# A change to a kernel

A Trainium2 kernel in raw Bass. Each change is traced through the code before it is run; then its result is given, and at the end why.

## The inputs

From the reference program:

~~~python
kernel_name = 'mk_macaron_d4_jaxref_r8_1ab274'
~~~

The reference program's inputs, by name, type and shape:

~~~text
L0_attn_x: float32 [1, 2048, 128]
L0_attn_w_qkv: float32 [128, 384]
L0_attn_w_out: float32 [128, 128]
L0_attn_pos_bias: float32 [44, 16]
L0_attn_scale_embed: float32 [44, 8]
L0_attn_if_gain: float32 [16]
L0_ffn_w_gate: float32 [352, 128]
L0_ffn_w_up: float32 [352, 128]
L0_ffn_w_down: float32 [128, 352]
L1_attn_wq: float32 [128, 128]
L1_attn_bq: float32 [128]
L1_attn_wk: float32 [128, 128]
L1_attn_bk: float32 [128]
L1_attn_wv: float32 [128, 128]
L1_attn_bv: float32 [128]
L1_attn_wo: float32 [128, 128]
L1_attn_bo: float32 [128]
L1_ffn_wqkv: float32 [2, 128, 1536]
L1_ffn_q_scale: float32 [2, 64]
L1_ffn_k_scale: float32 [2, 64]
L1_ffn_wo: float32 [2, 512, 128]
L1_ffn_ln_g: float32 [2, 128]
L1_ffn_ln_b: float32 [2, 128]
L1_ffn_w1: float32 [2, 128, 682]
L1_ffn_b1: float32 [2, 682]
L1_ffn_w2: float32 [2, 341, 128]
L1_ffn_b2: float32 [2, 128]
L2_attn_Wq: float32 [128, 128]
L2_attn_bq: float32 [128]
L2_attn_Wk: float32 [128, 128]
L2_attn_bk: float32 [128]
L2_attn_Wv: float32 [128, 128]
L2_attn_bv: float32 [128]
L2_attn_Wo: float32 [128, 128]
L2_attn_bo: float32 [128]
L2_ffn_w_router: float32 [8, 128]
L2_ffn_w1: float32 [128, 2048]
L2_ffn_w2: float32 [2048, 128]
L3_attn_Wq: float32 [128, 128]
L3_attn_bq: float32 [128]
L3_attn_Wk: float32 [128, 128]
L3_attn_bk: float32 [128]
L3_attn_Wv: float32 [128, 128]
L3_attn_bv: float32 [128]
L3_attn_Wp: float32 [128, 128]
L3_attn_bp: float32 [128]
L3_attn_rel_bias_table: float32 [32, 16]
L3_ffn_Wr: float32 [128, 8]
L3_ffn_br: float32 [8]
L3_ffn_W1: float32 [8, 128, 512]
L3_ffn_b1: float32 [8, 512]
L3_ffn_W2: float32 [8, 512, 128]
L3_ffn_b2: float32 [8, 128]
~~~

## The kernel

This version passes the check below. Parts that the changes do not touch are left out, as marked.

~~~python
from contextlib import ExitStack
import numpy as np
import concourse.bass as bass
from concourse import mybir
ALU = mybir.AluOpType
ACT = mybir.ActivationFunctionType
AXX = mybir.AxisListType.X
F32 = mybir.dt.float32
BF16 = mybir.dt.bfloat16
I32 = mybir.dt.int32
N = 2048
NT = 16
# ... lines 13 to 15 left out
NEG = -1.0e30
# ... lines 17 to 19 left out
def const_arrays():
    f = np.float32
    c = {}
    ident = np.eye(128, dtype=f)
# ... lines 24 to 40 left out
    first = np.where((np.arange(128)[:, None] < 64) & (j < 64), f(NEG), band).astype(f)
# ... lines 42 to 56 left out
    eye = np.eye(8, dtype=f).reshape(1, 64)
# ... lines 58 to 61 left out
    copy = np.arange(128) // 8 % 4
# ... lines 63 to 78 left out
class Queue:
# ... lines 80 to 95 left out
    def now(self):
        return (self.sem, self.count) if self.count else None
    def tt(self, o, a, b, op, *w):
        return self.do(lambda e: e.tensor_tensor(o, a, b, op), *w)
    def ts(self, o, a, s1, s2, op0, op1, *w):
        if op1 is None:
            return self.do(lambda e: e.tensor_scalar(o, a, s1, None, op0), *w)
        return self.do(lambda e: e.tensor_scalar(o, a, s1, s2, op0, op1), *w)
    def stt(self, o, a, s, b, op0, op1, *w):
        return self.do(lambda e: e.scalar_tensor_tensor(o, a, s, b, op0, op1), *w)
    def red(self, o, a, op, *w, neg=None, mag=None):
        return self.do(lambda e: e.tensor_reduce(o, a, AXX, op, negate=neg, apply_absolute_value=mag), *w)
    def copy(self, o, a, *w):
        return self.do(lambda e: e.tensor_copy(o, a), *w)
    def act(self, o, a, f, *w, bias=0.0, scale=1.0, acc=None):
        return self.do(lambda e: e.activation(o, a, f, bias=bias, scale=scale, accum_out=acc), *w)
    def fill(self, o, v, *w):
        return self.do(lambda e: e.memset(o, v), *w)
    def recip(self, o, a, *w):
        return self.do(lambda e: e.reciprocal(o, a), *w)
    def mm(self, parts, *w):
        def fn(e):
            for o, l, r, a, z in parts:
                last = e.matmul(o, l, r, start=a, stop=z, skip_group_check=True)
            return last
        return self.do(fn, *w)
    def tr(self, parts, ident, *w):
# ... lines 123 to 138 left out
        self.t, self.size, self.at = t, size, 0
    def f32(self, *shape, parts=128):
        n = int(np.prod(shape))
        a = self.t[0:parts, self.at:self.at + n]
        self.at += n + (n & 1)
        assert self.at <= self.size, ("arena", self.at, self.size)
        return shaped(a, shape)
    def bf16(self, *shape, parts=128):
        n = int(np.prod(shape))
        m = (n + 1) // 2
        a = self.t[0:parts, self.at:self.at + m].bitcast(BF16)
        self.at += m + (m & 1)
        assert self.at <= self.size, ("arena", self.at, self.size)
        return shaped(a[:, 0:n], shape)
# ... lines 153 to 158 left out
def bc(a, shape, *at):
    for x in at:
        a = a.unsqueeze(x)
    return a.broadcast_to(list(shape))
class Prog:
    pass
def build(nc, I, out, scr):
    ctx = ExitStack()
    with ctx:
# ... lines 168 to 172 left out
        g.I, g.scr = I, scr
# ... lines 174 to 182 left out
        g.wr = Arena(sb("WR", 4200), 4200)
        g.ar = Arena(sb("AR", 41500), 41500)
        ps = ctx.enter_context(nc.psum_tensor("ps", [128, 4096], F32))
        g.ps = ps
        g.bank = [ps[:, 512 * b:512 * b + 512] for b in range(8)]
        g.free = [None] * 8
        g.early = {}
        g.near_bias = None
        V, A, G, P, S = (Queue(sem(n)) for n in ("s_dve", "s_act", "s_pool", "s_pe", "s_sp"))
        g.V, g.A, g.G, g.P, g.S = V, A, G, P, S
# ... lines 193 to 201 left out
        g.ident, g.anti, g.shift, g.carry = (g.C[:, 128 * i:128 * i + 128] for i in range(4))
# ... lines 203 to 240 left out
    g.free = [None] * 8
def statistics(g, src, c, *w):
    V, G = g.V, g.G
    ts = [V.do(lambda e, k=k: e.bn_stats(g.st[:, 4 * c + k, :], src[k]), *w) for k in range(4)]
    for k in range(4):
        t = V.do(lambda e, k=k: e.bn_aggr(g.mv[:, 4 * c + k, :], g.st[:, 4 * c + k, :]), ts[k])
    cols = slice(4 * c, 4 * c + 4)
# ... lines 248 to 267 left out
def turn(g, src, dst, ready, scale=None, bias=None, shifted=False, banks=(0, 1)):
    A, V, P = g.A, g.V, g.P
    out = []
    for c in range(4):
# ... lines 272 to 274 left out
        cols = slice(512 * c, 512 * c + 512)
# ... lines 276 to 287 left out
def quant_scale(g, src, ng, m, *w):
    V = g.V
# ... lines 290 to 292 left out
    ts = V.ts(s, s, -(2.0 ** 22) / 6.0, -(2.0 ** 22) * 1e-12, ALU.mult, ALU.min, t)
# ... lines 294 to 296 left out
    V = g.V
# ... lines 298 to 304 left out
    return g.A.act(m[2], m[0], ACT.Copy, t, scale=2.0 ** 22)
def l0_ffn(g):
    V, A, G, P, S = g.V, g.A, g.G, g.P, g.S
    ar = g.ar
    tn = None
    if not g.l0_ready:
        g.l0_ready = True
        g.wr.at = 0
        g.wgu = g.wr.f32(704)
        g.wdt = g.wr.f32(3, 128)
        W = ar.f32(1120)
        wq = W[:, 0:768].rearrange("p (a b) -> p a b", a=6)
        tz = V.fill(W[:, 0:768], 0.0)
# ... lines 318 to 326 left out
        t, ts = quant_scale(g, w3, 70, m, t)
# ... lines 328 to 350 left out
    def scale_x(c):
        t, ts = quant_scale(g, x4(c), 32, mx[c % 2], tn[4 * c:4 * c + 4])
# ... lines 353 to 357 left out
        g.free[b] = tT[c] = A.act(g.XT[:, 512 * c:512 * c + 512], g.bank[b], ACT.Copy, t)
# ... lines 359 to 364 left out
        g.free[b] = A.act(SG[:, i % 2, :], g.bank[b][:, 0:352], ACT.Silu, tg, sgfree[i % 2])
# ... lines 366 to 377 left out
        g.free[b] = ty[c, k] = A.act(HT[0:96, c % 2, k, 2, :], g.bank[b][0:96, 256:384], ACT.Copy, t)
# ... lines 379 to 386 left out
    def round_h(c, ready, pieces):
        a, b, cc, s, r = mh
        ci = cc.bitcast(I32)
        t, ts = ready
# ... lines 391 to 409 left out
    th = gate(*u[1])
    round_x(3, r[3])
    for c in range(4):
        t, ts = quant_scale(g, h3[c % 3], 88, mh, th)
# ... lines 414 to 429 left out
        if c < 3:
            u = [up(c + 1, k) for k in (2, 3)]
            gate(*u[0])
            th = gate(*u[1])
# ... lines 434 to 439 left out
def l0_attn(g):
    V, A, G, P, S = g.V, g.A, g.G, g.P, g.S
    ar = g.ar
    I = g.I
    W = ar.f32(512)
# ... lines 445 to 454 left out
    NPR, LS, LT = 12, 4, 8
# ... lines 456 to 472 left out
    tw = g.d_w.load(S, sel32, I["c_sel"])
    tz = G.fill(W2, 0.0)
# ... lines 475 to 493 left out
    g.free[2] = g.free[3] = [g.free[2], g.free[3]]
# ... lines 495 to 518 left out
        for gr in range(6):
# ... lines 520 to 576 left out
    def value_steps(c):
        pair = {}
        def spread(j):
            b = (5, 6, 0, 1)[j % (2 if c < 2 else 4)]
            t = P.mm([(g.bank[b], sel[:, j % 2, :], ET[:, c % 2, j // 2, :], True, True)], tet[c, j // 2],
                     g.free[b], tsel)
            s = j % NPR
            o = PAD + 512 * c - OFFS[j]
            pair[j] = V.tt(PV[s], g.bank[b], VT[:, o:o + 512], ALU.mult, t, pvf[s], tv, tq[:c + 1])
            g.free[b] = pair[j]
            if j == NJ - 1:
                etf[c % 2] = t
            if j % 2:
                pair[j] = G.tt(PV[s - 1], PV[s - 1], PV[s], ALU.add, pair[j], pair[j - 1])
                pvf[s] = pair[j]
# ... lines 592 to 625 left out
        self.all, self.by, self.token, self.bank = [], {}, {}, {}
        self.left = {b: [] for b in self.banks}
    def add(self, key, q, us, rank, emit, after, opens=0, closes=None, table=None):
# ... lines 629 to 634 left out
        done, free, table = {}, {}, {}
# ... lines 636 to 687 left out
def l1_ffn(g):
    V, A, G, P, S = g.V, g.A, g.G, g.P, g.S
    ar = g.ar
    I = g.I
# ... lines 692 to 695 left out
    XF = g.XN
    wts = []
    g.wr.at = 0
    for l in range(2):
        m = g.wr if l == 0 else ar
        wts.append(dict(WQ=m.f32(1536), WO=m.f32(4, 128), W1=m.f32(682), W2=m.f32(3, 128), B1=m.f32(6), LG=m.f32(2),
                        B2=m.f32(128), QS=m.f32(4, 64)))
# ... lines 703 to 717 left out
    KTA = ar.f32(4, 64 + 2048)
    RQ = ar.f32(4, 256)
    QK = ar.f32(3, 1024)
    T2 = ar.f32(2, 1024)
    SQ = ar.f32(2, 1024)
# ... lines 723 to 728 left out
    PB = ar.f32(3, 8, 128)
# ... lines 730 to 737 left out
    tz = [V.fill(g.XT[64:128, 0:1], 0.0), G.fill(KTA[:, :, 0:64], 0.0),
# ... lines 739 to 741 left out
    tok, bank = st.token, st.bank
# ... lines 743 to 752 left out
    def chunk_in(l, c):
        w4 = [("in", 4 * c + k) for k in range(4)] if l == 0 else [("final", 0, c)]
        own, over = (slice(512 * c, 512 * c + 512), slice(512 * c + 1, 512 * c + 513))
# ... lines 756 to 776 left out
    def project(l, i):
# ... lines 778 to 783 left out
        q3, t2, s2 = QK[:, n % 3, :], T2[:, n % 2, :], SQ[:, n % 2, :]
        def before(k, key):
            return [(key,) + divmod(n - k, 16)] if n >= k else []
        def mm(j):
            def f(w):
                return P.mm([(g.bank[bank["proj", l, i, j]], x, wts[l]["WQ"][:, 512 * j:512 * j + 512], True, True)], w)
            st.add(("proj", l, i, j), "pe", 0.87, rank + j, f, need, opens=2 if j < 2 else 1)
# ... lines 791 to 794 left out
        def rotate(j):
            def f(w):
                src = g.bank[bank["proj", l, i, j]].rearrange("p (h d) -> p h d", h=8)
                o1 = q3[:, 512 * j:512 * j + 512].rearrange("p (h d) -> p h d", h=8)
                o2 = t2[:, 512 * j:512 * j + 512].rearrange("p (h d) -> p h d", h=8)
                V.tt(o1, src, bc(r4[:, 2 * j, :], [128, 8, 64], 1), ALU.mult, w)
                V.tt(o2[:, :, 0:32], src[:, :, 32:64], bc(r4[:, 2 * j + 1, 0:32], [128, 8, 32], 1), ALU.mult)
                return V.tt(o2[:, :, 32:64], src[:, :, 0:32], bc(r4[:, 2 * j + 1, 32:64], [128, 8, 32], 1), ALU.mult)
# ... lines 803 to 805 left out
        def plus(j):
            a, b = q3[:, 512 * j:512 * j + 512], t2[:, 512 * j:512 * j + 512]
            st.add(("add", l, i, j), "pool", 1.2, rank + 20 + j, lambda w: G.tt(a, a, b, ALU.add, w), [("rot", l, i, j)])
        for j in (1, 0):
            mm(j)
# ... lines 811 to 817 left out
        def power(w):
            t = G.tt(r, r, g.half[:, :], ALU.pow, w, g.t_half)
            return G.ts(r, r, 1e12, None, ALU.min, None, t)
        st.add(("pow", l, i), "pool", 3.15, rank + 18, power, [("norm", l, i)])
        ko = q3[:, 512:1024].rearrange("p (h d) -> p h d", h=8)
        st.add(("unit", l, i), "pool", 1.05, rank + 25,
               lambda w: G.tt(ko, ko, bc(r[:, 8:16], [128, 8, 64], 2), ALU.mult, w), [("pow", l, i), ("add", l, i, 1)])
        mm(2)
        st.add(("v", l, i), "act", 0.6, rank + 30,
               lambda w: A.act(VS[:, n % 6, :], g.bank[bank["proj", l, i, 2]], ACT.Copy, w),
# ... lines 828 to 837 left out
    def turn_qk(l, i):
        n = tile(l, i)
        rank = 100 * n + 40
        def tr(key, o):
            def f(w):
                b = bank[key, l, i]
                return P.tr([(g.bank[b][:, 128 * k:128 * k + 128], QK[:, n % 3, o + 128 * k:o + 128 * k + 128])
                             for k in range(4)], g.ident, w)
            return f
        st.add(("turnq", l, i), "pe", 0.5, rank, tr("turnq", 0), [("add", l, i, 0)], opens=1)
        st.add(("qt", l, i), "act", 0.6, rank,
               lambda w: A.act(QT[:, n % 2, :, :].rearrange("p a b -> p (a b)"), g.bank[bank["turnq", l, i]], ACT.Copy, w),
               [("turnq", l, i)] + ([("scores",) + divmod(n - 2, 16)] if n >= 2 else []), closes=("turnq", l, i))
        st.add(("turnk", l, i), "pe", 0.5, rank, tr("turnk", 512), [("unit", l, i)], opens=1)
        st.add(("kt", l, i), "act", 0.6, rank,
               lambda w: A.act(KTA[:, :, 64 + 128 * i:192 + 128 * i],
                               g.bank[bank["turnk", l, i]].rearrange("p (a b) -> p a b", a=4), ACT.Copy, w),
               [("turnk", l, i)] + ([("scores", 0, k) for k in (i, i + 1) if k < 16] if l else []),
               closes=("turnk", l, i))
    def attend(l, i):
# ... lines 858 to 860 left out
        def scores(w):
            parts = []
            for b in (b0, b1):
                parts.append((g.bank[b].rearrange("p (s k) -> p s k", s=4), g.identb[:, :],
                              bc(band[:, 1 if i == 0 else 0, :], [128, 4, 128], 1), True, False))
# ... lines 866 to 872 left out
            return P.mm(parts, w)
# ... lines 874 to 884 left out
        def exps(k):
            def f(w):
                for s in range(4 * k, 4 * k + 4):
                    h = 2 * (s % 4) + s // 4
                    t = A.act(PB[:, n % 3, s, :], s8[:, s, :], ACT.Exp, w, scale=rn[:, n % 4, h:h + 1],
                              bias=nb[:, n % 2, s:s + 1], acc=rs[:, n % 3, s:s + 1])
# ... lines 891 to 894 left out
        def share(w):
            t = V.recip(rs[:, n % 3, :], rs[:, n % 3, :], w)
            return V.tt(PB[:, n % 3, :, :], PB[:, n % 3, :, :], bc(rs[:, n % 3, :], [128, 8, 128], 2), ALU.mult, t)
# ... lines 898 to 900 left out
        def turn_p(k):
            def f(w):
                b = bank["tp%d" % k, l, i]
                return P.tr([(g.bank[b][:, 128 * s:128 * s + 128], PB[:, n % 3, 4 * k + s, :]) for s in range(4)],
                            g.ident, w)
# ... lines 906 to 908 left out
            if k == 0:
                st.add(("pt0", l, i), "act", 0.6, rank + 6, lambda w: A.act(o, g.bank[bank["tp0", l, i]], ACT.Copy, w),
                       [("tp0", l, i)] + free, closes=("tp0", l, i))
            else:
                st.add(("pt1", l, i), "dve", 0.69, rank + 7, lambda w: V.copy(o, g.bank[bank["tp1", l, i]], w),
# ... lines 914 to 916 left out
        def values(w):
# ... lines 918 to 926 left out
            return P.mm(parts, w)
# ... lines 928 to 930 left out
        st.add(("ot", l, i), "act", 0.6, rank + 9,
               lambda w: A.act(OT[:, n % 2, :, :].rearrange("p a b -> p (a b)"), g.bank[bank["values", l, i]], ACT.Copy, w),
               [("values", l, i)] + ([("out",) + divmod(n - 2, 16)] if n >= 2 else []), closes=("values", l, i))
        st.add(("out", l, i), "pe", 0.95, rank + 9,
               lambda w: P.mm([(g.bank[bank["out", l, i]][:, 0:128], OT[:, n % 2, k, :], wts[l]["WO"][:, k, :],
# ... lines 936 to 939 left out
    def feed(l, c):
        m = 4 * l + c
        rank = 100 * tile(l, 4 * c + 3) + 70
        own = XF[:, 4 * c:4 * c + 4, :]
# ... lines 944 to 947 left out
        st.add(("last", l, c), "pool", 0.25, rank, lambda w: G.copy(XC[:, c, :], XF[:, 4 * c + 3, 64:128], w),
               got + ([("shift", 0, c + 1)] if l and c < 3 else []))
        st.add(("half", l, c), "pool", 0.65, rank, lambda w: G.copy(h2[:, :, 0:64], own[:, :, 0:64], w),
               got + before(2, "th"))
        def shift(w):
            o = g.bank[bank["shift", l, c]][:, 0:256].rearrange("p (a b) -> p a b", b=64)
            parts = [(o, g.shift, own[:, :, 64:128], True, False),
                     (o[:, 1:4, :], g.carry, own[:, 0:3, 64:128], False, c == 0)]
            if c:
                parts.append((o[:, 0, :], g.carry, XC[:, c - 1, :], False, True))
            return P.mm(parts, w)
        st.add(("shift", l, c), "pe", 1.0, rank, shift, got + ([("last", l, c - 1)] if c else []), opens=1)
        st.add(("moved", l, c), "act", 0.4, rank,
               lambda w: A.act(h2[:, :, 64:128], g.bank[bank["shift", l, c]][:, 0:256].rearrange("p (a b) -> p a b", b=64),
                               ACT.Copy, w), [("shift", l, c)] + before(2, "th"), closes=("shift", l, c))
        st.add(("bias", l, c), "pool", 1.05, rank + 3,
               lambda w: G.tt(own, own, bc(wts[l]["B2"], [128, 4, 128], 1), ALU.add, w),
               [("shift", l, c), ("last", l, c), ("half", l, c), ("w", l)])
        cols = slice(4 * c, 4 * c + 4)
        def stats(w):
            ts = [V.do(lambda e, k=k: e.bn_stats(g.st[:, 4 * c + k, :], h2[:, k, :]), w) for k in range(4)]
            for k in range(4):
                t = V.do(lambda e, k=k: e.bn_aggr(g.mv[:, 4 * c + k, :], g.st[:, 4 * c + k, :]), ts[k])
            return V.ts(g.rs[:, cols], g.mv[:, cols, 1], 1e-5, None, ALU.add, None, t)
        st.add(("stats", l, c), "dve", 2.0, rank + 1, stats, [("half", l, c), ("moved", l, c)])
        st.add(("rstd", l, c), "pool", 0.8, rank + 1,
               lambda w: G.tt(g.rs[:, cols], g.rs[:, cols], g.half[:, cols], ALU.pow, w, g.t_half), [("stats", l, c)])
        four = [h2[:, k, :] for k in range(4)]
        st.add(("center", l, c), "dve", 1.05, rank + 2, lambda w: center(g, four, four, c, w)[-1], [("rstd", l, c)])
        def th(w):
            b = bank["th", l, c]
            return P.tr([(g.bank[b][:, 128 * k:128 * k + 128], h2[:, k, :]) for k in range(4)], g.ident, w)
        st.add(("th", l, c), "pe", 0.5, rank + 3, th, [("center", l, c)], opens=1)
        rh = XH[:, m % 2, :]
        st.add(("xh", l, c), "act", 0.75, rank + 3,
               lambda w: A.act(rh, g.bank[bank["th", l, c]], ACT.Identity, w, scale=wts[l]["LG"][:, 0:1],
                               bias=wts[l]["LG"][:, 1:2]),
               [("th", l, c), ("w", l)] + (before(2, "up0") + before(2, "up1") + before(2, "up2")), closes=("th", l, c))
        def size(k):
            return min(128, 341 - 128 * k)
        def gate(k):
            def f(w):
                o = 341 + 128 * k
                return P.mm([(g.bank[bank["gate%d" % k, l, c]][0:size(k), :], wts[l]["W1"][:, o:o + size(k)], rh,
                              True, True)], w)
            st.add(("gate%d" % k, l, c), "pe", 0.87, rank + 4, f, [("xh", l, c)], opens=1)
        def gelu(k):
            r = size(k)
            st.add(("gelu%d" % k, l, c), "act", 0.65, rank + 4,
                   lambda w: A.act(GS[0:r, k, :], g.bank[bank["gate%d" % k, l, c]][0:r, :], ACT.Gelu, w,
                                   bias=wts[l]["B1"][0:r, 3 + k:4 + k]),
                   [("gate%d" % x, l, c) for x in range(3)] + before(1, "mul%d" % k), closes=("gate%d" % k, l, c),
                   table="gelu")
        def up(k):
            r = size(k)
            def f(w):
                return P.mm([(g.bank[bank["up%d" % k, l, c]][0:r, :], wts[l]["W1"][:, 128 * k:128 * k + r], rh,
                              True, True)], w)
            st.add(("up%d" % k, l, c), "pe", 0.87, rank + 5, f, [("xh", l, c)], opens=1)
            st.add(("mul%d" % k, l, c), "dve", 0.69, rank + 5,
                   lambda w: V.stt(HT[0:r, m % 2, k, :], g.bank[bank["up%d" % k, l, c]][0:r, :],
# ... lines 1009 to 1016 left out
        def down(w):
# ... lines 1018 to 1023 left out
            return P.mm(parts, w)
        st.add(("down", l, c), "pe", 2.7, rank + 6, down, [("mul%d" % k, l, c) for k in range(3)], opens=1)
        xs = own.rearrange("p a b -> p (a b)")
        def final(w):
            return V.tt(xs, g.bank[bank["down", l, c]], xs, ALU.add, w)
        st.add(("final", l, c), "dve", 0.7, rank + 7, final, [("down", l, c), ("bias", l, c)], closes=("down", l, c))
        if l == 1:
            def join(w):
                x4 = g.X[:, 4 * c:4 * c + 4, :]
                t = V.stt(x4, own, 0.5, x4, ALU.mult, ALU.add, w)
                settled(g, c, t)
                return t
            st.add(("join", l, c), "dve", 2.8, rank + 8, join, [("final", l, c)])
    for l in range(2):
        for c in range(4):
            chunk_in(l, c)
            for i in range(4 * c, 4 * c + 4):
                tables(l, i)
                project(l, i)
                turn_qk(l, i)
                attend(l, i)
            feed(l, c)
    for k in given:
        st.add(k, "none", 0.0, -1000, lambda w, k=k: tok[k], [])
    st.emit()
def attn8(g, pre, names, scale, causal):
    V, A, G, P, S = g.V, g.A, g.G, g.P, g.S
    ar = g.ar
    I = g.I
    W = ar.f32(6 if causal else 4, 128)
    bqk = ar.f32(4 if causal else 2)
    bvb = ar.f32(2, 128)
    MK = ar.f32(4)
    trot = []
    def load_rotation(c):
        cols = slice(512 * c, 512 * c + 512)
        trot.append((g.d_r, g.d_h, g.d_b, g.d_scr)[c].load(S, ROT[:, :, cols], I["c_rot8"][:, :, cols]))
    if causal:
        g.wr.at = 0
        ROT = g.wr.f32(2, 2048)
        load_rotation(0)
    for k in range(len(names)):
        g.d_w.load(S, W[:, k, :], I[pre + names[k]])
    g.d_w.load(S, bqk, I[pre + "bqk"])
    g.d_w.load(S, MK, I["c_rep"])
    tw = g.d_w.load(S, bvb, I[pre + "bvo"])
    if causal:
        for c in range(1, 4):
# ... lines 1072 to 1082 stand in the diff
    MX = ar.f32(2, 4, 4, 4)
    MN = ar.f32(2, 4, 128)
    OT = ar.f32(2, 512)
    RD = ar.f32(2, 4, 4)
    thb = None
    if causal:
        BF, BN, thb = g.near_bias
        NB = ar.f32(2, 2, 256)
# ... lines 1091 to 1105 stand in the diff
    trc = {}
    def compact(c, k):
# ... lines 1108 to 1144 stand in the diff
        t = P.mm([(g.bank[b][:, 0:128], g.XT[:, 128 * i:128 * i + 128], W[:, 2, :], True, True)], g.free[b], tT[i // 4])
# ... lines 1146 to 1166 stand in the diff
    mxf, mnf, otf = ([None] * 2 for _ in range(3))
    pbf = [None] * 4
    tm, te, tot, tmx = {}, {}, {}, {}
    ring = [0]
    def spare():
        b = 5 + ring[0] % 3
        ring[0] += 1
        return b
    def keys_of(n, st):
        return 128 * (4 * stages[n][1] + st + 1) if causal else N
    def low(n, kt):
        return max(0, 128 * (kt - 4 * stages[n][1])) if causal else 0
    def max_pair(n, half, st, kc):
        gr, qc = stages[n]
        s, i = gr % slots, 4 * qc + st
        w = min(512, keys_of(n, st) - 512 * kc)
        near = causal and 128 * (i + 1) > 512 * kc and 512 * kc + w > 128 * (i - 1)
        need(tsp, (gr, qc, 0))
        need(tsp, (gr, kc, 1))
        out = []
        for h in (2 * half, 2 * half + 1):
            b = spare()
            t = P.mm([(g.bank[b][:, 0:w], MQK[32 * h:32 * h + 32, 0, s, 128 * i:128 * i + 128],
                       MQK[32 * h:32 * h + 32, 1, s, 512 * kc:512 * kc + w], True, True)],
                     g.free[b], tsp[gr, qc, 0], tsp[gr, kc, 1])
            o = 384 + 512 * kc - 128 * (i - 1)
            bias = BN[:, 4 * gr + h, o:o + w] if near else None
            out.append((n, h, st, kc, w, b, bias, t))
        return out
    def max_reduce(units):
        for n, h, st, kc, w, b, bias, t in units:
            o = MX[:, n % 2, h, st, kc:kc + 1]
            if bias is None:
                g.free[b] = V.red(o, g.bank[b][:, 0:w], ALU.max, t, mxf[n % 2])
            else:
                x = h % 2
                g.free[b] = jf[x] = V.do(lambda e, x=x, b=b, w=w, bias=bias, o=o: e.tensor_tensor_reduce(
                    junk[:, x, 0:w], g.bank[b][:, 0:w], bias, 1.0, NEG, ALU.add, ALU.max, o), t, mxf[n % 2], thb, jf[x])
    def max_close(n):
        q, nk = n % 2, (stages[n][1] + 1 if causal else 4)
        o = MN[:, q, :, 8:128:32].rearrange("p i h -> p h i")
        tmx[n] = mxf[q] = V.red(o, MX[:, q, :, :, 0:nk], ALU.max, V.now(), mnf[q], tmn, neg=True)
    def max_rows(n):
        gr, qc = stages[n]
        q, s, b = n % 2, gr % slots, spare()
        mnf[q] = P.tr([(g.bank[b][:, 128 * i:128 * i + 128], MN[:, q, i, :]) for i in range(4)], g.ident, tmx[n], g.free[b])
        x = QK[:, 0, s, 512 * qc:512 * qc + 512]
        g.free[b] = tm[n] = V.tt(x, x, g.bank[b], ALU.add, mnf[q], tsp[gr, qc, 0])
    def score_pair(n, kt, u):
        gr, qc = stages[n]
        s, lo, b = gr % slots, low(n, kt), 2 * u
        parts = []
        for k in range(2):
            h = 2 * u + k
            parts.append((g.bank[b + k][:, lo:512], QK[32 * h:32 * h + 32, 1, s, 128 * kt:128 * kt + 128],
                          QK[32 * h:32 * h + 32, 0, s, 512 * qc + lo:512 * qc + 512], True, True))
        return P.mm(parts, g.free[b], g.free[b + 1], tm[n], tsp[gr, kt // 4, 1])
    def near_cols(n, kt):
        qc = stages[n][1]
        a, z = max(128 * kt, 512 * qc), min(128 * kt + 256, 512 * qc + 512)
        return (a, z) if causal and z > a else None
    def bias_by_adding(n, kt, t):
        gr, qc = stages[n]
# ... lines 1230 to 1232 left out
    def exp_near(n, kt, t):
        gr, qc = stages[n]
# ... lines 1235 to 1238 left out
        dst = PB[:, x, :].rearrange("p (a b) -> p a b", a=2)
        lo, hi = a - 512 * qc, z - 512 * qc
        nb = NB[:, y, :, 0:w]
        tc = A.act(nb, src[:, :, lo:hi], ACT.Copy, t, nbf[y])
        free = [tc]
        tp = G.tt(nb, nb, BF[:, 4 * gr:4 * gr + 2, a - 128 * kt:z - 128 * kt], ALU.add, tc, thb)
        if hi < 512:
            free.append(A.act(dst[:, :, hi:512], src[:, :, hi:512], ACT.Exp, t, pbf[x], scale=scale))
        g.free[0] = g.free[1] = free
        def last():
            te[n, kt, 0] = nbf[y] = A.act(dst[:, :, lo:hi], nb, ACT.Exp, tp, pbf[x], scale=scale)
        return last
    def exp_pair(n, kt, u, t):
        b, x, lo = 2 * u, (2 * kt + u) % 4, low(n, kt)
        src = g.ps[:, 512 * b:512 * b + 1024].rearrange("p (a b) -> p a b", a=2)[:, :, lo:512]
        dst = PB[:, x, :].rearrange("p (a b) -> p a b", a=2)[:, :, lo:512]
        te[n, kt, u] = g.free[b] = g.free[b + 1] = A.act(dst, src, ACT.Exp, t, pbf[x], thb, scale=scale)
    def value_step(n, kt):
        gr, lo = stages[n][0], low(n, kt)
        x = 2 * kt % 4
        need(tvv, kt)
        parts = [(g.bank[O][32 * h:32 * h + 32, lo:512], VF[:, 144 * kt + 9 * (4 * gr + h):144 * kt + 9 * (4 * gr + h) + 32],
                  PB[:, x + h // 2, 512 * (h % 2) + lo:512 * (h % 2) + 512], kt == 0, kt == last_kt[n])
                 for h in range(4)]
        t = P.mm(parts, te[n, kt, 0], te[n, kt, 1], g.free[O] if kt == 0 else None, tvv[kt], tov)
        pbf[x] = pbf[x + 1] = t
        if kt == last_kt[n]:
            q = n % 2
            if n % 4 == 3:
                skf[gr % slots] = t
            g.free[O] = tot[n] = A.act(OT[:, q, :], g.bank[O], ACT.Copy, t, otf[q])
    def finish(n):
        gr, qc = stages[n]
        q, b = n % 2, spare()
        t = P.tr([(g.bank[b][:, 128 * k:128 * k + 128], OT[:, q, 128 * k:128 * k + 128]) for k in range(4)],
                 g.ident, tot[n], g.free[b])
# ... lines 1275 to 1277 left out
        g.free[b] = V.tt(AO[:, 4 * qc:4 * qc + 4, 32 * gr:32 * gr + 32].rearrange("p i (h d) -> p i h d", h=4),
                         v[:, :, :, 0:8], bc(RD[:, q, :, :], [128, 4, 4, 8], 3), ALU.mult, t)
    steps = [(n, kt) for n in range(16) for kt in range(last_kt[n] + 1)]
    area = [(512 - low(n, kt)) / 512.0 for n, kt in steps]
    if causal:
        area = [0.15 + 0.85 * x + (0.35 if near_cols(n, kt) else 0.0) for (n, kt), x in zip(steps, area)]
    begin, at = {}, 0.0
    for (n, kt), a in zip(steps, area):
        begin.setdefault(n, at)
        at += a
# ... lines 1288 to 1295 left out
    rate = min(1.0, full[15] / begin[15]) if causal else 1.0
# ... lines 1297 to 1307 left out
    def next_pairs(half, limit, most):
        out = []
        while done[half] < len(units) and upto[done[half]] <= limit and len(out) < most:
            n, st, kc = units[done[half]]
            out += [(n, half, st, kc)]
            done[half] += 1
        return out
    def closed():
        k = min(done)
        n = units[k][0] if k < len(units) else 16
        while len(tmx) < n:
            rows_due.append(len(tmx))
            max_close(len(tmx))
    def step_products(n, kt, goal):
        pairs = [next_pairs(half, goal, 3) for half in (1, 0)]
        order = [p[i] for i in range(3) for p in pairs if i < len(p)]
        near = near_cols(n, kt)
        need(tsp, (stages[n][0], kt // 4, 1))
        if order:
            max_reduce(max_pair(*order.pop(0)))
        t0 = score_pair(n, kt, 0)
        t1 = score_pair(n, kt, 1)
        if near:
            t1 = bias_by_adding(n, kt, t1)
            last = exp_near(n, kt, t0)
        else:
            exp_pair(n, kt, 0, t0)
        exp_pair(n, kt, 1, t1)
        if near:
            last()
        for x in order:
            max_reduce(max_pair(*x))
    V.fill(g.bank[O], 0.0, g.free[O])
    g.free[O] = V.now()
    for c in range(5):
        if c < 4:
            for k in (1, 0):
# ... lines 1345 to 1353 stand in the diff
        background.extend(value_rows(i) for i in range(8, 16))
        background.extend(spread_step(1, c, 0) for c in (3, 2, 1, 0))
# ... lines 1356 to 1371 stand in the diff
            max_rows(rows_due.pop(0))
# ... lines 1373 to 1383 stand in the diff
        if fin_due:
            finish(fin_due.pop(0))
        elif background:
            background.pop(0)()
        if j >= 1:
            pn, pk = steps[j - 1]
            value_step(pn, pk)
            if pk == last_kt[pn]:
                fin_due.append(pn)
                if slots == 2 and pn % 4 == 3 and stages[pn][0] + 2 < 4:
                    up = (0, 1, 2, 3) if stages[pn][0] % 2 == 0 else (3, 2, 1, 0)
                    background.extend(spread_step(stages[pn][0] + 2, c, k) for c in up for k in (1, 0))
        p += area[j]
    value_step(*steps[-1])
    if fin_due:
        finish(fin_due.pop(0))
    finish(15)
    tao = [V.now()] * NT
    tb = G.tt(g.X, g.X, bc(bvb[:, 1, :], [128, NT, 128], 1), ALU.add, tw, tn)
    tT = turn(g, AO, g.XT, tao)
    for c in range(4):
        b = 2 + c % 2
        t = P.mm([(g.bank[b][:, 128 * k:128 * k + 128], g.XT[:, 512 * c + 128 * k:512 * c + 128 * k + 128], W[:, 3, :],
                   True, True) for k in range(4)], tT[c], g.free[b])
        xs = g.X[:, 4 * c:4 * c + 4, :].rearrange("p a b -> p (a b)")
        g.free[b] = V.tt(xs, g.bank[b], xs, ALU.add, t, tb)
        settled(g, c, g.free[b])
def l1_attn(g):
    attn8(g, "L1a_", ("wq", "wk", "wv", "wo"), 0.25, False)
def l3_attn(g):
    attn8(g, "L3a_", ("wq", "wk", "wv", "wo", "wqr", "wkr"), 8.0 ** -0.5, True)
def l2_attn(g):
    V, A, G, P, S = g.V, g.A, g.G, g.P, g.S
    ar = g.ar
    I = g.I
    W = ar.f32(4, 128)
    bq = ar.f32(2)
# ... lines 1421 to 1426 left out
    tw = g.d_w.load(S, sc, I["c_sc"])
    QT = ar.f32(2048)
    KV = ar.f32(2, 256)
    VO = ar.f32(NT, 130)
# ... lines 1431 to 1436 left out
    to = G.fill(VO[:, :, 128:130], 1.0)
    tq = []
    for c in range(4):
        b = 2 + c % 2
        t = P.mm([(g.bank[b], W[:, 0, :], g.XT[:, 512 * c:512 * c + 512], True, True)], tT[c], g.free[b], tw)
        g.free[b] = A.act(QT[:, 512 * c:512 * c + 512], g.bank[b], ACT.Relu, t, bias=bq[:, 0:1])
# ... lines 1443 to 1445 left out
    for i in range(NT):
        b = 4 + i % 2
        t = P.mm([(g.bank[b][:, 0:256], g.XT[:, 128 * i:128 * i + 128],
                   W[:, 1:3, :].rearrange("p a b -> p (a b)"), True, True)], g.free[b], tT[i // 4])
        t1 = V.tt(KV[:, i % 2, 0:128], g.bank[b][:, 0:128], bb[:, 0, :], ALU.add, t, kvf[i % 2])
        t2 = V.tt(VO[:, i, 0:128], g.bank[b][:, 128:256], bb[:, 1, :], ALU.add)
        g.free[b] = t2
        for k in range(2):
            t = V.ts(KS[:, i, k, :], KV[:, i % 2, 0:128], 0.0, sc[:, i, k:k + 1], ALU.max, ALU.mult, t1)
        kvf[i % 2] = t
        tk += [t, t2]
    for k in range(2):
        t = P.mm([(g.bank[6 + k][:, 0:129], KS[:, i, k, :], VO[:, i, 0:129], i == 0, i == NT - 1) for i in range(NT)],
                 g.free[6 + k], tk, to)
        V.tt(R4[:, k, 0:128], g.bank[6 + k][:, 0:128], g.blk8, ALU.mult, t)
        g.free[6 + k] = tr4 = V.ts(R4[:, k, 128:144], g.blk, g.bank[6 + k][:, 128:129], None, ALU.mult, None)
    tf = [None, None]
    tao = []
    for i in range(NT):
        b = 2 + i % 2
        q = i % 2
        t = P.mm([(g.bank[b][:, 0:288], QT[:, 128 * i:128 * i + 128], R4.rearrange("p a b -> p (a b)"), True, True)],
                 g.free[b], tq, tr4)
        t = V.ts(T1[:, q, :], g.bank[b][:, 0:144], sc[:, i, 0:1], None, ALU.mult, None, t, tf[q])
        t = V.stt(T3[:, q, :], g.bank[b][:, 144:288], sc[:, i, 1:2], T1[:, q, :], ALU.mult, ALU.add, t)
        g.free[b] = t
        t = V.ts(T3[:, q, 128:144], T3[:, q, 128:144], 1e-4, None, ALU.max, None, t)
        t = V.recip(T3[:, q, 128:144], T3[:, q, 128:144], t)
        t = V.tt(g.XN[:, i, :].rearrange("p (h d) -> p h d", h=16), T3[:, q, 0:128].rearrange("p (h d) -> p h d", h=16),
                 bc(T3[:, q, 128:144], [128, 16, 8], 2), ALU.mult, t, tT)
        tf[q] = t
        tao.append(t)
    tb = G.tt(g.X, g.X, bc(bb[:, 2, :], [128, NT, 128], 1), ALU.add, tn, tw)
    g.P.wait(tk)
    tT = turn(g, g.XN, g.XT, tao)
    for c in range(4):
        b = 4 + c % 2
        t = P.mm([(g.bank[b][:, 128 * k:128 * k + 128], g.XT[:, 512 * c + 128 * k:512 * c + 128 * k + 128], W[:, 3, :],
                   True, True) for k in range(4)], tT[c], g.free[b])
        xs = g.X[:, 4 * c:4 * c + 4, :].rearrange("p a b -> p (a b)")
        g.free[b] = V.tt(xs, g.bank[b], xs, ALU.add, t, tb)
        settled(g, c, g.free[b])
def near_bias(g):
    V, A, G, P, S = g.V, g.A, g.G, g.P, g.S
    top = Arena(g.ar.t, 41500)
    top.at = 41500 - 9216 - 10240
# ... lines 1492 to 1494 left out
    BN = top.bf16(16, 640)
    g.wr.at = 0
    xn = g.wr.f32(1552)
    HR = g.wr.bf16(16, 256)
    antib = g.wr.bf16(128)
# ... lines 1500 to 1504 left out
    def rest():
        t0 = P.mm([(g.bank[6][0:16, 0:384], tab, hot[:, 0:384], True, True)], t, g.free[6])
        t1 = P.mm([(g.bank[7][0:16, 0:384], tab, hot[:, 384:768], True, True)], g.free[7])
        t0 = V.tt(neg[:, 0:384], neg[:, 0:384], g.bank[6][0:16, 0:384], ALU.add, t0)
        t1 = V.tt(neg[:, 384:768], neg[:, 384:768], g.bank[7][0:16, 0:384], ALU.add, t1)
        g.free[6], g.free[7] = t0, t1
        tn = g.d_scr.load(S, g.scr["bias"], neg, t0, t1)
        S.wait(tn)
        src = g.scr["bias"]
# ... lines 1514 to 1519 left out
        made.append(G.copy(antib, g.anti))
        made.append(G.fill(BN[:, :, 0:384], 0.0))
        made.append(G.copy(HR, HB, tl))
        tl = G.copy(HP[:, 0], HB, load_bias(1, made[2]))
        tl = G.tt(HB, HB, HP[:, 0], ALU.subtract, tl)
        tl = G.copy(HP[:, 1], HB, tl)
        made.append(G.tt(HP[:, 2], HB, HP[:, 1], ALU.subtract, tl))
    def table_step(k, b):
        if k < 8:
            t = P.mm([(g.bank[b], antib, HR[:, 2 * k:2 * k + 2, :], True, True)], g.free[b], made)
            o = BN[:, 2 * k:2 * k + 2, 384:640]
        else:
            j = 2 * (k - 8)
            t = P.mm([(g.bank[b], antib, HP[:, m, j:j + 2, :], m == 0, m == 2) for m in range(3)], g.free[b], made)
            o = BF[:, j:j + 2, :]
        g.free[b] = A.act(o, g.bank[b].rearrange("p (a b) -> p a b", a=2), ACT.Copy, t)
# ... lines 1536 to 1538 left out
def moe(g, nf, top2):
    V, A, G, P, S = g.V, g.A, g.G, g.P, g.S
    ar = g.ar
    I = g.I
# ... lines 1543 to 1547 left out
    LT = ar.f32(2, 8, 8)
    g.d_w.load(S, WR, I[pre + "wr"])
    g.d_w.load(S, BR, I[pre + "br"]) if not top2 else None
    tw = g.d_w.load(S, LT, I["c_lt"])
    if not top2:
# ... lines 1553 to 1556 left out
        tw = g.d_w.load(S, B2, I[pre + "b2"])
# ... lines 1558 to 1567 left out
    BE = ar.f32(NT, 64)
    TM = ar.f32(NT, 64)
    tn = normalize(g, g.X, g.XN)
    hf, nup, txs = {}, [0], [None] * NT
    def ups(e, c, *w):
        th = []
        for m1 in range(nf):
            b = nup[0] % 4
            nup[0] += 1
            t = P.mm([(g.bank[b], W1[:, e, 128 * m1:128 * m1 + 128], g.XT[:, 512 * c:512 * c + 512], True, True)],
# ... lines 1578 to 1581 left out
            elif m1 % 2 or e == 0:
                t = A.act(o, g.bank[b], ACT.Relu, t, hf.get((m1, c)), tw, bias=B1[:, e, m1:m1 + 1])
            else:
                t = V.ts(o, g.bank[b], B1[:, e, m1:m1 + 1], 0.0, ALU.add, ALU.max, t, hf.get((m1, c)))
            g.free[b] = t
            th.append(t)
        return e, c, th
    def turn_in(c):
        b = 4 + c % 2
        t = P.tr([(g.bank[b][:, 128 * k:128 * k + 128], g.XN[:, 4 * c + k, :]) for k in range(4)],
                 g.ident, g.free[b], tn[4 * c:4 * c + 4])
        g.free[b] = A.act(g.XT[:, 512 * c:512 * c + 512], g.bank[b], ACT.Copy, t)
        return g.free[b]
    def logits():
        return P.mm([(g.bank[6][:, 8 * i:8 * i + 8], g.XT[:, 128 * i:128 * i + 128], WR, True, True) for i in range(NT)],
                    tT, tw, g.free[6])
    tT = [turn_in(0), turn_in(1)]
    first = ups(0, 0, tT[0])
# ... lines 1600 to 1602 left out
    if top2:
        t = V.copy(L, lg, t)
    else:
        t = V.tt(L, lg, bc(BR, [128, NT, 8], 1), ALU.add, t, tw)
    g.free[6] = t
    s8, s88 = [128, NT, 8], [128, NT, 8, 8]
    t = V.red(m, L, ALU.max, t)
    t = V.tt(L, L, bc(m, s8, 2), ALU.subtract, t)
# ... lines 1611 to 1613 left out
    t = V.tt(L, L, bc(m, s8, 2), ALU.mult, t)
    be = BE.rearrange("p i (e j) -> p i e j", e=8)
    tm = TM.rearrange("p i (e j) -> p i e j", e=8)
    pe, pj = bc(L, s88, 3), bc(L, s88, 2)
    last = t
    for i in range(NT):
        t = V.tt(be[:, i], pj[:, i], pe[:, i], ALU.is_gt, last)
        t2 = V.tt(tm[:, i], pj[:, i], pe[:, i], ALU.is_equal)
    t = V.tt(TM, TM, bc(LT[:, 0, :, :].rearrange("p a b -> p (a b)"), [128, NT, 64], 1), ALU.mult, t2, tw)
    t = V.tt(BE, BE, TM, ALU.add, t)
    tr = V.red(L2.rearrange("p i e -> p (i e)"), BE.rearrange("p i (e j) -> p (i e) j", e=8), ALU.add, t)
    if top2:
        t = V.stt(L2, L2, 1.5, L, ALU.is_lt, ALU.mult, tr)
        t = V.red(m, L2, ALU.add, t)
        t = V.recip(m, m, t)
        t = V.ts(m, m, 0.5, None, ALU.mult, None, t)
        tg = V.tt(L2, L2, bc(m, s8, 2), ALU.mult, t)
    else:
        t = V.tt(BE, BE, bc(LT[:, 1, :, :].rearrange("p a b -> p (a b)"), [128, NT, 64], 1), ALU.add, tr)
        for i in range(NT):
            t2 = V.tt(tm[:, i], be[:, i], pj[:, i], ALU.mult, t)
        t2 = V.red(BE[:, :, 0:8], TM.rearrange("p i (e j) -> p i e j", e=8), ALU.add, t2, t)
        t3 = V.ts(BE[:, :, 8:16], L2, 0.5, None, ALU.is_lt, None, t)
        t = V.ts(BE[:, :, 0:8], BE[:, :, 0:8], 0.8, None, ALU.is_lt, None, t2)
        t = V.tt(BE[:, :, 0:8], BE[:, :, 0:8], BE[:, :, 8:16], ALU.max, t, t3)
        t = V.tt(L2, BE[:, :, 0:8], L, ALU.mult, t)
        tg = V.ts(L2, L2, 0.5, None, ALU.mult, None, t)
    if bias_steps:
        bias_steps[0]()
    def gate_bias(c):
        b = 4 + c % 2
        t = P.tr([(g.bank[b][0:8, 128 * k:128 * k + 128], L2[:, 4 * c + k, :]) for k in range(4)], g.ident, tg, g.free[b])
        t = g.free[b] = A.act(GT[:, 512 * c:512 * c + 512], g.bank[b][0:8, :], ACT.Copy, t)
        return c, t
    def gate_add(c, t):
        b = 6 + c % 2
        t = P.mm([(g.bank[b][:, 128 * k:128 * k + 128], GT[:, 512 * c + 128 * k:512 * c + 128 * k + 128], B2,
                   True, True) for k in range(4)], t, tw, g.free[b])
        xs = g.X[:, 4 * c:4 * c + 4, :].rearrange("p a b -> p (a b)")
        g.free[b] = V.tt(xs, g.bank[b], xs, ALU.add, t, txs[4 * c:4 * c + 4])
        txs[4 * c:4 * c + 4] = [g.free[b]] * 4
    todo, gates = [first], []
# ... lines 1656 to 1668 left out
def moe_down(g, what, HT, W2, L2, nf, hf, tg, txs):
    e, c, th = what
# ... lines 1671 to 1683 left out
    g.free[b] = txs[4 * c + 3]
# ... lines 1685 to 1714 left out
    for pre, src, names, tr in (("L1a_", "L1_attn_", ("wq", "wk", "wv", "wo"), True),
                                ("L3a_", "L3_attn_", ("Wq", "Wk", "Wv", "Wp"), False),
                                ("L2a_", "L2_attn_", ("Wq", "Wk", "Wv", "Wo"), True)):
# ... lines 1718 to 1743 left out
def program(nc, arrays):
    named, I = {}, {}
    for name, v in arrays.items():
        named["in_" + name] = v
        I[name] = nc.dram_tensor("in_" + name, v.shape, mybir.dt.from_np(v.dtype), kind="ExternalInput").ap()
    out = nc.dram_tensor("out_0", (128, NT, 128), F32, kind="ExternalOutput").ap()
    scr = {"parts": nc.dram_tensor("scr_parts", (2, 3, 128, 2048), BF16, kind="Internal").ap(),
           "bias": nc.dram_tensor("scr_bias", (16, 768), F32, kind="Internal").ap()}
# ... lines 1752 to 1761 left out
~~~

## The check

Each version is built for the chip and then run in the instruction-level simulator with its race detector on. The run must end, and the outputs must be finite and agree with the reference within bounds. A version can fail by a data race, a semaphore race, a deadlock, NaN or inf, wrong values, a read of memory that it has not written, or a refusal by the build. The simulator fills memory that was never written with NaN and refuses most reads of bytes that still belong to an earlier tile.

## Change 1, to the kernel above

~~~diff
--- before.py
+++ after.py
@@ -1072,11 +1072,14 @@
             load_rotation(c)
     slots = 2 if causal else 4
     RC = ar.f32(2, 2048)
-    REP = ar.f32(4, 128)
+    EYE = ar.f32(32)
+    ONE = ar.f32(128)
+    PART = ar.bf16(2, 2, 128)
+    if not causal:
+        g.wr.at = 0
+    HL = (ar if causal else g.wr).bf16(2, 2, 2048)
     QK = ar.f32(2, slots, 2048)
     MQK = ar.bf16(2, slots, 2048)
-    HI = ar.bf16(3, 512)
-    RAW = ar.f32(3, 512)
     VF = ar.f32(NT * 144 + 24)
     VV = VF[:, 0:NT * 144].rearrange("p (a b c) -> p a b c", a=NT, b=16)
     AO = g.XN
@@ -1091,15 +1094,22 @@
         nbf, nnb = [None, None], [0]
         junk = ar.bf16(2, 512)
         jf = [None, None]
-        F2 = ar.f32(2, 512)
         f2f = [None, None]
     PB = ar.f32(4, 1024)
+    F2 = PB[:, 0, :].rearrange("p (a b) -> p a b", a=2)
     assert not causal or ar.at <= 41500 - 9216
     tmn = G.fill(MN.rearrange("p a b c -> p (a b c)"), 0.0)
-    trep = None
+    tz = [G.fill(ONE, 0.0), G.fill(PART.rearrange("p k a b -> p (k a b)"), 0.0)]
     for gr in range(4):
-        one = g.ident[:, 32 * gr:32 * gr + 32].rearrange("p (h d) -> p h d", h=4)
-        trep = G.copy(REP[:, gr, :].rearrange("p (h n d) -> p h n d", h=4, n=4), bc(one, [128, 4, 4, 8], 2))
+        own = slice(32 * gr, 32 * gr + 32)
+        te0 = G.copy(EYE[own, :], g.ident[own, own], G.now())
+    eye = EYE.rearrange("p (h d) -> p h d", h=4)
+    trep = G.copy(ONE.rearrange("p (h n d) -> p h n d", h=4, n=4)[:, :, 0, :], eye, te0)
+    for k in range(2):
+        for y in range(2):
+            x = PART[:, k, y, :].rearrange("p (h n d) -> p h n d", h=4, n=4)
+            for n in ((0, 1), (2, 3))[y] if k == 0 else ((0, 2), (1, 3))[y]:
+                trep = G.copy(x[:, :, n, :], eye, te0)
     tov = [G.fill(VV[:, :, :, 8:9], 1.0), G.fill(VF[:, NT * 144:NT * 144 + 24], 0.0)]
     tn = normalize(g, g.X, g.XN)
     tT = turn(g, g.XN, g.XT, tn)
@@ -1108,37 +1118,43 @@
         b, b2 = 2 * k, 2 * k + 1
         cols = slice(512 * c, 512 * c + 512)
         t = P.mm([(g.bank[b], W[:, k, :], g.XT[:, cols], True, True)], g.free[b], tT[c], tw)
+        hi, lo = HL[:, 0, k, cols], HL[:, 1, k, cols]
         if not causal:
-            g.free[b] = trc[c, k] = A.act(RC[:, k, cols], g.bank[b], ACT.Identity, t, bias=bqk[:, k:k + 1])
+            tr = A.act(RC[:, k, cols], g.bank[b], ACT.Identity, t, bias=bqk[:, k:k + 1])
+            g.free[b] = th = A.act(hi, g.bank[b], ACT.Identity, t, bias=bqk[:, k:k + 1])
+            trc[c, k] = tr, V.tt(lo, RC[:, k, cols], hi, ALU.subtract, th)
             return
         t2 = P.mm([(g.bank[b2], W[:, 4 + k, :], g.XT[:, cols], True, True)], g.free[b2])
         g.free[b] = t = V.stt(RC[:, k, cols], g.bank[b], bqk[:, k:k + 1], ROT[:, 0, cols], ALU.add, ALU.mult, t, trot[c])
         g.free[b2] = t2 = V.stt(F2[:, k, :], g.bank[b2], bqk[:, 2 + k:3 + k], ROT[:, 1, cols], ALU.add, ALU.mult,
                                    t2, f2f[k])
-        trc[c, k] = f2f[k] = G.tt(RC[:, k, cols], RC[:, k, cols], F2[:, k, :], ALU.add, t, t2)
+        tr = f2f[k] = G.tt(RC[:, k, cols], RC[:, k, cols], F2[:, k, :], ALU.add, t, t2)
+        th = A.act(hi, RC[:, k, cols], ACT.Copy, tr)
+        trc[c, k] = tr, G.tt(lo, RC[:, k, cols], hi, ALU.subtract, th)
     tsp = {}
-    hif = [None] * 3
-    nhi = [0]
-    background, later = [], []
-    in_head, nsp = [False], [0]
+    background = []
+    phase, nsp = ["first"], [0]
     skf = [None] * slots
-    def spread(gr, c, k, b):
-        s, x = gr % slots, nhi[0] % 3
-        nhi[0] += 1
-        cols = slice(512 * c, 512 * c + 512)
-        t = P.mm([(g.bank[b], REP[:, gr, :], RC[:, k, cols], True, True)], g.free[b], trc[c, k], trep)
-        traw = g.free[b] = A.act(RAW[:, x, :], g.bank[b], ACT.Copy, t, hif[x])
-        thi = A.act(HI[:, x, :], RAW[:, x, :], ACT.Copy, traw)
+    def spread(gr, c, k):
+        s = gr % slots
+        own, cols = slice(32 * gr, 32 * gr + 32), slice(512 * c, 512 * c + 512)
+        if phase[0] == "head":
+            nsp[0] += 1
+            b = 2 * (nsp[0] % 2)
+            b2 = b + 1
+        else:
+            b, b2 = spare(), spare()
+        t2 = P.mm([(g.bank[b2], PART[own, k, y, :], HL[own, y, k, cols], y == 0, y == 1) for y in range(2)],
+                  g.free[b2], trc[c, k][1], trep)
+        t = P.mm([(g.bank[b], ONE[own, :], RC[own, k, cols], True, True)], g.free[b], trc[c, k][0])
+        to = MQK[:, k, s, cols]
+        t2 = V.copy(to, g.bank[b2], t2) if phase[0] == "first" and not causal else A.act(to, g.bank[b2], ACT.Copy, t2)
         if k:
-            tqk = G.ts(QK[:, 1, s, cols], RAW[:, x, :], MK[:, 0:1], MK[:, 3:4], ALU.mult, ALU.add, traw, tw, skf[s])
+            t = A.act(QK[:, 1, s, cols], g.bank[b], ACT.Identity, t, tw, skf[s], bias=MK[:, 3:4])
         else:
-            tqk = G.ts(QK[:, 0, s, cols], RAW[:, x, :], MK[:, 0:1], None, ALU.mult, None, traw, tw, skf[s])
-        return gr, c, k, x, thi, tqk
-    def spread_low(gr, c, k, x, thi, tqk):
-        s = gr % slots
-        t = V.stt(MQK[:, k, s, 512 * c:512 * c + 512], HI[:, x, :], MK[:, 1 + k:2 + k], RAW[:, x, :], ALU.mult, ALU.add,
-                  thi, tw)
-        hif[x] = tsp[gr, c, k] = [t, tqk]
+            t = A.act(QK[:, 0, s, cols], g.bank[b], ACT.Copy, t, skf[s])
+        g.free[b], g.free[b2] = t, t2
+        tsp[gr, c, k] = [t2, t]
     tvv = {}
     def project_v(i):
         b = spare()
@@ -1146,21 +1162,12 @@
         tvv[i] = g.free[b] = V.tt(VV[:, i, :, 0:8], g.bank[b][:, 0:128].rearrange("p (h d) -> p h d", h=16),
                                   bvb[:, 0, :].rearrange("p (h d) -> p h d", h=16), ALU.add, t, tw, tov)
     def spread_step(gr, c, k):
-        def step():
-            nsp[0] += 1
-            later.append(spread(gr, c, k, nsp[0] % 4 if in_head[0] else spare()))
-        return step
+        return lambda: spread(gr, c, k)
     def value_rows(i):
         return lambda: project_v(i)
-    def flush():
-        while later:
-            spread_low(*later.pop(0))
     def need(table, key):
         while key not in table:
-            if later:
-                flush()
-            else:
-                background.pop(0)()
+            background.pop(0)()
     O = 4
     stages = [(gr, qc) for gr in range(4) for qc in ((0, 1, 2, 3) if (gr % 2 == 0) == causal else (3, 2, 1, 0))]
     last_kt = [4 * qc + 3 if causal else NT - 1 for gr, qc in stages]
@@ -1345,9 +1352,10 @@
                 compact(c, k)
         if c >= 1:
             for k in (1, 0):
-                later.append(spread(0, c - 1, k, 5 + k))
-        flush()
-    in_head[0] = True
+                spread(0, c - 1, k)
+    phase[0] = "head"
+    if causal:
+        pbf[0] = f2f
     if causal:
         background.extend(value_rows(i) for i in range(8))
         background.extend(spread_step(1, c, 1) for c in range(4))
@@ -1356,16 +1364,12 @@
     else:
         for i in range(NT):
             project_v(i)
-        background.extend(spread_step(gr, c, k) for gr in range(1, slots) for c in range(4) for k in (1, 0))
+        background.extend(spread_step(gr, c, k) for c in range(4) for k in (1, 0) for gr in range(1, slots))
     goal = full[0] + 1e-6 if causal else target(0.0)
     while (background and not causal) or upto[min(done)] <= goal:
         for half in (1, 0):
-            was = later[:]
-            del later[:]
             for x in next_pairs(half, goal, 1):
                 max_reduce(max_pair(*x))
-            for x in was:
-                spread_low(*x)
             if background:
                 background.pop(0)()
         if rows_due:
@@ -1373,11 +1377,10 @@
         closed()
     while rows_due:
         max_rows(rows_due.pop(0))
-    in_head[0] = False
+    phase[0] = "loop"
     p = 0.0
     for j, (n, kt) in enumerate(steps):
         step_products(n, kt, target(p + area[j]))
-        flush()
         if rows_due:
             max_rows(rows_due.pop(0))
         closed()
~~~

### Trace

1. The hunks, in order.
- Hunk 1: `REP`, `HI` and `RAW` go. `EYE`, `ONE`, `PART` and `HL` arrive, with `HL` in WR when not causal and in AR when causal.
- Hunk 2: `F2` becomes a view of `PB[:, 0, :]`. GpSimd now builds `EYE`, `ONE` and `PART`.
- Hunk 3: `compact` also writes `HL` hi and lo, and `trc` becomes a pair. `spread` is two products into two banks with two evacuations. `spread_low`, `later`, `hif` and `nhi` go.
- Hunk 4: `flush` goes, and `need` only pops `background`.
- Hunks 5 to 7: the head loops lose `later`, `phase` replaces `in_head`, `pbf[0] = f2f` is added, and the non-causal background order changes.

2. Space, causal, in fp32 words, since the assert has a hard limit of 41500 - 9216 = 32284.
- W 768, bqk 4, bvb 256, MK 4: 1032.
- RC 4096: 5128. EYE 32, ONE 128, PART 256: 5544. HL 4096: 9640.
- QK 8192: 17832. MQK 4096: 21928. VF 2328: 24256.
- MX 128, MN 1024, OT 1024, RD 32: 26464. NB 1024, junk 512: 28000. PB 4096: 32096.

From an empty arena this is 188 words (752 bytes) under the limit. Non-causal, AR is 774 + 4096 + 416 + 16384 + 8192 + 2328 + 2208 + 4096 = 38494, under 41500. `HL` needs 4096 words of WR from `at = 0`, under 4200. All three fit.

3. Constant setup. Is any part of `ONE` or `PART` read before it is written? `tz` fills both on GpSimd. The first `EYE` copy waits `G.now()`, the later fill's count, and each next copy waits the one before. `te0` therefore stands for both fills and all four row blocks. The Trainium skill warns that consecutive Pool instructions are no barrier between cores; here explicit waits stand between them. The `ONE` and `PART` copies wait `te0` and write disjoint column groups. `trep` is the last count, and the first matmul of `spread` waits it. Closed.

4. Do the constants give the right values? `EYE[p, j]` is 1 where p mod 32 = j. `ONE` puts that at n = 0 only, so output partition 32h+d gets RC row 32gr+8h+d and every other partition gets zero. That replaces the multiply by `MK[:, 0:1]`. For k = 1 the bias `MK[:, 3:4]` is added as before.

`PART` with k = 0 puts hi in copies 0 and 1 and lo in 2 and 3. With k = 1 hi goes to 0 and 2 and lo to 1 and 3. A 32-row product thus sums hi·hi, hi·lo, lo·hi and lo·lo. `HL[own, y, k, cols]` matches `hi = HL[:, 0, k, cols]` and `lo = HL[:, 1, k, cols]`. Every partition of `MQK` is written, so no NaN enters.

5. `compact`, non-causal, c = 0, k = 1. Bank 2 is read by two ScalarE instructions, `tr` then `th`, and `g.free[b] = th` is the larger count of one semaphore, so it covers both reads. The subtraction on VectorE waits `th`, which covers the write of `RC` too. Its inputs are both in SBUF.

Causal: `tr` is the GpSimd add, `th` on ScalarE waits `tr`, and the GpSimd subtraction waits `th`. GpSimd reads its own earlier `RC` output across that wait chain. Its operands are all in SBUF. `g.free[b]` and `g.free[b2]` are still the VectorE reads of those banks. Closed.

6. `F2` over `PB` slot 0. Does an exponential overwrite a half still being read? `F2[:, k, :]` is written by `V.stt` after `f2f[k]`, and read by the GpSimd add whose token becomes `f2f[k]`. Before the steps, `pbf[0] = f2f` hands both final tokens over. The first writer of slot 0, at kt = 0, waits `pbf[x]` (`exp_near` in both writes, `exp_pair` directly). The line selecting `x` in `exp_near` is left out; `value_step` reads x = 2·kt mod 4, so kt = 0 is slot 0. Lists of tokens already pass as waits elsewhere (`g.free[0] = g.free[1] = free`). Closed.

7. `spread` banks, first trip: c = 1, k = 1, phase "first". `b, b2 = spare(), spare()` gives 5 and 6; k = 0 gives 7 and 5. The second use of 5 waits `g.free[5]`, the evacuation token of the first. `compact` holds banks 0 to 3, and bank 4 is O.

Head: `nsp` 1 gives banks 2 and 3, `nsp` 2 gives 0 and 1, against `compact`'s stored tokens. Loop: `spare()` again. `max_pair` calls `need` before it takes banks, and `max_reduce` sets the free tokens straight after, so no `spread` runs between taking a bank and setting its token. Two fresh banks of three are always distinct. Closed.

8. Matmul legality. Each operand pair shares `own`, a 32-row group at 0, 32, 64 or 96, as `max_pair` and `score_pair` already slice. `PART` and `HL` are both bf16, `ONE` and `RC` both fp32; 512 columns fill one bank. The Trainium skill says different row tiles must not write one bank at the same time. Both products into `b2` use the same rows, and the next user of that bank waits for its evacuation. `start` is `y == 0` and `stop` is `y == 1`, one open group in the bank.

9. Removed waits. `hif` protected `RAW` and `HI`, which are gone. `MQK` slot reuse, causal gr = 2 into slot 0: the writer waits `t2`, a TensorE count after every earlier product of gr = 0, because that spread is queued only after gr 0's last `value_step`. The Trainium skill states that MATMULs complete in program order. `QK` waits `t` and `skf[s]`. The VectorE update of `QK` in `max_rows` reached TensorE through `tm[n]`, so the ScalarE overwrite is ordered after it as well.

10. Deadlock by `need`: each popped spread sets `tsp` at once, so a key appears no later than with `later`. The non-causal list holds all gr 1 to 3 and is drained by the head loop. Each token is made before its use in one program order, so no cycle arises. In the "first" phase, `V.copy` and `A.act` read different banks.

11. WR in `l1_attn`. Does anything live there? `l1_ffn` sets `g.wr.at = 0` and allocates fresh weights; `near_bias` and the causal branch do the same. `l0_ffn` keeps `wgu` there under `l0_ready`, which belongs to layer 0. The weight loads of `l1_ffn` and the layer ends are left out. No printed line reads old WR contents after or during `l1_attn`. New reuse of WR needs the same inter-layer ordering as `ar`, which `l1_attn` already overwrites by DMA at its start.

12. Names: `spare` and `ring` are defined before the first call of `spread`; `REP`, `RAW` and `HI` have no printed use left; `tr` and `th` inside `compact` are local.

13. Weighing: no fault found. The riskiest new accesses are `HL` in WR, whose neighbours in time are partly unprinted, and `F2` in `PB`, closed by `pbf[0] = f2f`. The tight space sum closes with 188 words spare. The forecast is a pass.

Verdict before the run: it passes the check (chance of passing: 83 in 100).

### Result

The version passed the check. It also gave the right result on a Trainium2 chip.

## Why change 1 passed

A near version failed with a data race:

~~~text
RaceCondition: Serialization hazard (Pool instruction with Q7 core 2 writing SBUF partitions 32-47 then Pool instruction with Q7 core 0 writing SBUF partitions 32-47): the earlier instruction is Pool instruction #409 and engine Pool is only synchronized with Pool instructions through #406 when the current instruction issues; two Q7 cores both reading, or both writing, the same 16 SBUF partitions at the same time can corrupt data and hang the Pool engine (seen on trn2 hardware). Make the Pool engine wait for the earlier instruction's completion before it issues the current one.
Earlier instruction:
[cut]
~~~

From that version to this one:

~~~diff
--- before.py
+++ after.py
@@ -1103,12 +1103,12 @@
     for gr in range(4):
         own = slice(32 * gr, 32 * gr + 32)
-        te0 = G.copy(EYE[own, :], g.ident[own, own])
+        te0 = G.copy(EYE[own, :], g.ident[own, own], G.now())
     eye = EYE.rearrange("p (h d) -> p h d", h=4)
-    trep = G.copy(ONE.rearrange("p (h n d) -> p h n d", h=4, n=4)[:, :, 0, :], eye, te0, tz)
+    trep = G.copy(ONE.rearrange("p (h n d) -> p h n d", h=4, n=4)[:, :, 0, :], eye, te0)
     for k in range(2):
         for y in range(2):
             x = PART[:, k, y, :].rearrange("p (h n d) -> p h n d", h=4, n=4)
             for n in ((0, 1), (2, 3))[y] if k == 0 else ((0, 2), (1, 3))[y]:
-                trep = G.copy(x[:, :, n, :], eye, te0, tz)
+                trep = G.copy(x[:, :, n, :], eye, te0)
     tov = [G.fill(VV[:, :, :, 8:9], 1.0), G.fill(VF[:, NT * 144:NT * 144 + 24], 0.0)]
     tn = normalize(g, g.X, g.XN)
~~~

The easiest place to break was the setup of the constants on GpSimd. The fills of `ONE` and `PART` start at partition 0, so core 2 writes partitions 32-47. Each copy into `EYE[own, :]` starts at 32·gr, and cores count from the operand's start partition, so for gr = 1 core 0 writes partitions 32-47. The bytes differ, but the partitions are the same.

The line that keeps it right is `te0 = G.copy(EYE[own, :], g.ident[own, own], G.now())`. The first copy waits for the last fill and each later copy for the one before. The `ONE` and `PART` copies, back at start 0, wait `te0`, a count that covers all of these.

The near version lacked `G.now()` there and gave `tz` only to the later copies. Its message names core 2, then core 0, both writing 32-47, with Pool synchronised only through #406 when #409 mattered. Likely #409 is one of the full-partition fills and the current instruction is the gr = 1 copy; the printed part does not name them. The deciding rule, that two cores must not write the same 16 partitions unordered, comes from the message.

The trace in hindsight. Step 3 decided it: it followed `G.now()` from the fills through the four copies to `te0`. It argued from bytes read before they are written and the skill's no-barrier warning, not from core 0 and core 2 meeting on partitions 32-47 in different buffers, and step 13 ranked `HL` and `F2` as riskier. The space sums recount to 32096 against 32284 and to 38494. Step 2's empty arena, step 6's slot selection in `exp_near`, step 4's contents of `MK` and step 11's lifetime of WR rested on left-out lines; the passing run settles these for the checker, and the chip's right result agrees with them.

To carry over. When a change adds GpSimd instructions whose operands start at different partitions, map cores from each start partition and check that a wait separates any two that put different cores on the same 16 partitions, even when they write different buffers.
